# A change to a kernel

A Trainium2 kernel in raw Bass. Each change is traced through the code before it is run; then its result is given, and at the end why.

## The inputs

From the reference program:

~~~python
kernel_name = 'mk_metaformer_d1_conv_nchw384_r2_8828d5'
~~~

The reference program's inputs, by name, type and shape:

~~~text
x: float32 [1, 192, 128, 128]
L0_conv_spatial_interaction: float32 [1, 1, 128, 128]
L0_conv_ln_w: float32 [192]
L0_conv_ln_b: float32 [192]
L0_conv_w_qkv: float32 [576, 192]
L0_conv_w_dw: float32 [576, 1, 3, 3]
L0_conv_w_proj: float32 [192, 192]
L0_conv_temperature: float32 [8, 1, 1]
L0_ffn_gate_w: float32 [192, 4]
L0_ffn_gate_b: float32 [4]
L0_ffn_w1: float32 [4, 192, 768]
L0_ffn_b1: float32 [4, 768]
L0_ffn_w2: float32 [4, 768, 192]
L0_ffn_b2: float32 [4, 192]
~~~

## The kernel

This version passes the check below. Parts that the changes do not touch are left out, as marked.

~~~python
import concourse.bass as bass
from concourse import mybir
from contextlib import ExitStack
FP32 = mybir.dt.float32
F32R = mybir.dt.float32r
ALU = mybir.AluOpType
ACT = mybir.ActivationFunctionType
AX = mybir.AxisListType.X
C = 192
H = W = 128
ROWS = 4
TOK = ROWS * W
NB = H // ROWS
CA = 128
CB = C - CA
# ... lines 16 to 18 left out
E = 4
HID = 4 * C
CH = HID // 128
NCH = E * CH
LAG = 2
ZT = [(0, 128), (128, 128), (256, 128), (384, G2), (480, G2)]
QK = 3
KX = 3
PE_TAPS = [0, 1, 2]
# ... lines 28 to 31 left out
class Step:
# ... lines 33 to 50 left out
    def within(self, lo, hi):
        return not self.static or lo <= self.val <= hi
def wait(eng, sem, value):
    if isinstance(value, int) and value <= 0:
        return
    eng.wait_ge(sem, value)
# ... lines 57 to 65 left out
def build(nc, x, spat, ln_w, ln_b, w_qkv, w_dw, w_proj, temperature, gate_w, gate_b, w1, b1, w2, b2, out):
    top = ExitStack()
    with top:
        def sb(stack, name, shape, dt=FP32):
            return stack.enter_context(nc.sbuf_tensor(name, shape, dt))
        def sem(name):
            return top.enter_context(nc.semaphore(name))
# ... lines 73 to 78 left out
        ident = sb(top, "ident", [128, 128])
        w1_ah = sb(top, "w1_ah", [CA, NCH * 128], F32R)
        w1_al = sb(top, "w1_al", [CA, NCH * 128], F32R)
        w1_ch = sb(top, "w1_ch", [128, NCH * 128], F32R)
# ... lines 83 to 91 stand in the diff
        mt = sb(top, "mt", [G2, 2, C])
        xh_a = sb(top, "xh_a", [CA, 2, TOK], F32R)
        xl_a = sb(top, "xl_a", [CA, 2, TOK], F32R)
        x_c = sb(top, "x_c", [128, 2, TOK], F32R)
        tn = sb(top, "tn", [128, ROWS, 2 * 128])
        xtok = sb(top, "xtok", [128, 2, ROWS, C])
        stat = sb(top, "stat", [128, 2, ROWS, 6])
        mv = sb(top, "mv", [128, 2, ROWS, 2])
# ... lines 100 to 105 left out
        with p1:
# ... lines 107 to 146 left out
            ld_w = sem("ld_w")
            ld_zero = sem("ld_zero")
            ld_x = [sem("ld_x0"), sem("ld_x1")]
            ld_s = [sem("ld_s0"), sem("ld_s1")]
            st_xt = [sem("st_xt0"), sem("st_xt1")]
            st_v = sem("st_v")
            ld_e = sem("ld_e")
            e_hi, e_lo = sem("e_hi"), sem("e_lo")
            const = sem("const")
            su_v, su_t, su_a = sem("su_v"), sem("su_t"), sem("su_a")
            xt_t, xt_a = sem("xt_t"), sem("xt_a")
            stats = sem("stats")
            r_link, r_ok = sem("r_link"), sem("r_ok")
            tn_ok, tn_dup = sem("tn_ok"), sem("tn_dup")
            ac_t = sem("ac_t")
            hi_ok, lo_ok = sem("hi_ok"), sem("lo_ok")
            z_t, z_a = sem("z_t"), sem("z_a")
            carry = sem("carry")
            dw_t, dw_l = sem("dw_t"), [sem(f"dw_l{ct}") for ct in range(QK)]
            qs_ok, sq_ok = sem("qs_ok"), sem("sq_ok")
            q_t, q_a, gr_t = sem("q_t"), sem("q_a"), sem("gr_t")
            row_z = sem("row_z")
            at_v, at_t, at_a, at_p = sem("at_v"), sem("at_t"), sem("at_a"), sem("at_p")
            FIRST, LAST, LO, HI = -2, NB + 2, 3, NB - 6
            def slots(n):
                if n.static and n.val == 0:
                    return 1, ROWS
                if n.static and n.val == NB:
                    return 0, 1
# ... lines 176 to 182 stand in the diff
                    if b.within(0, NB - 1):
                        wait(sp, xt_t, b.val - 1)
                        cols = bass.ds(b.val * TOK, TOK)
                        sp.dma_start(xc_a[:, b.par, :], x_view[0:CA, cols]).then_inc(ld_x[b.par], 16)
                        sp.dma_start(xc_b[:, b.par, :], x_view[CA:C, cols]).then_inc(ld_x[b.par], 16)
                n_w = [0]
                def load_w(dst, src):
                    n_w[0] += 1
                    sp.dma_start(dst, src).then_inc(ld_w, 16)
                load_x(Step(0, 0))
                for ct, (o, m) in enumerate(ZT):
                    load_w(wn[0:m, ct, :], w_qkv[o:o + m, :])
                load_w(lnw_bb[:, :], ln_w.rearrange("(a c) -> a c", a=1).to_broadcast([128, C]))
                load_w(lnb_bb[:, :], ln_b.rearrange("(a c) -> a c", a=1).to_broadcast([128, C]))
                dw_rows = w_dw.rearrange("o a y x -> o (a y x)")
                load_w(wdw[:, :, :], dw_rows[0:QK * 128, :].rearrange("(t p) k -> p t k", p=128))
                load_w(wdw_v[:, :, :], dw_rows[2 * C:3 * C, :].rearrange("(t p) k -> p t k", p=G2))
# ... lines 200 to 218 stand in the diff
                w2_rows = w2.rearrange("e (m p) d -> p (e m) d", p=128)
                def stage_piece(n):
                    wait(sp, e_lo, n)
                    if n == 0:
                        dst = stage[:, :].rearrange("p (e h) -> p e h", e=E)
                        sp.dma_start(dst, w1_rows[0:CA]).then_inc(ld_e, 32)
                    elif n == 1:
                        for o in (0, CB):
                            dst = stage[o:o + CB, :].rearrange("p (e h) -> p e h", e=E)
                            sp.dma_start(dst, w1_rows[CA:C]).then_inc(ld_e, 16)
                    else:
                        k = NCH // 2
                        dst = stage[:, 0:k * C].rearrange("p (m d) -> p m d", d=C)
                        sp.dma_start(dst, w2_rows[:, (n - 2) * k:(n - 1) * k, :]).then_inc(ld_e, 32)
                def step(i):
                    load_x(i + 4)
                    b = i + 2
                    if b.within(0, NB - 1):
                        sp.wait_ge(xt_a, 2 * b.val + 2)
# ... lines 238 to 240 left out
                    if n.within(0, NB):
                        wait(sp, qs_ok, QK * (n.val - 1))
# ... lines 243 to 247 left out
                    if i.within(0, NB - 1):
                        sp.wait_ge(z_a, 5 * i.val + 5)
# ... lines 250 to 253 left out
                steps(sp, step, FIRST, LAST, LO, HI)
                for n in range(1, 4):
                    stage_piece(n)
                sp.wait_ge(ld_zero, 32)
                for p in (0, 1):
                    sp.wait_ge(st_xt[p], 16 * NB // 2)
# ... lines 260 to 266 stand in the diff
                nc.gpsimd.memset(zwin[1][:, :, :, :], 0.0).then_inc(const, 1)
# ... lines 268 to 284 stand in the diff
                def step(i):
                    n = i - 1
                    if n.within(0, NB):
# ... lines 288 to 291 left out
                        for ct in range(QK):
                            pool.wait_ge(dw_l[ct], n_dve * (n.val + 1))
                            nc.gpsimd.tensor_tensor(qs[:, n.par, ct, lo:hi, :], acc[:, ct, lo:hi, :],
                                                    s_bc[:, n.par, lo:hi, :], ALU.mult).then_inc(qs_ok, 1)
                    b = i + 2
                    if b.within(0, NB - 1):
# ... lines 298 to 300 left out
                        base = links * b.val
                        def link(k, ins):
                            ins.then_inc(r_link, 1)
                            pool.wait_ge(r_link, base + k)
# ... lines 305 to 313 left out
                        nc.gpsimd.tensor_tensor(rstd[:, b.par, :], t[2], t[1], ALU.mult).then_inc(r_ok, 1)
# ... lines 315 to 322 left out
                nc.gpsimd.tensor_scalar(n2[:, 1, :], pw[:, 0, 0:QK], -1.0, 0.0, ALU.mult, ALU.add).then_inc(at_p, 1)
                pool.wait_ge(at_p, 1)
                nc.gpsimd.tensor_tensor(n2[:, 2, :], n2[:, 0, :], n2[:, 1, :], ALU.pow).then_inc(at_p, 1)
# ... lines 326 to 334 stand in the diff
                    nc.scalar.activation(wq_ch[:, o:o + m], zb[ct % 2][:, 128:128 + m], ACT.Copy).then_inc(su_a, 1)
                act.wait_ge(su_t, 11)
                nc.scalar.activation(s_tok[:, :], db[0][:, 0:128], ACT.Copy).then_inc(su_a, 1)
# ... lines 338 to 344 stand in the diff
                        c = ROWS * n.val - 1 + t
                        act.wait_ge(q_t, c + 1)
                        wait(act, gr_t, c - 1)
                        nc.scalar.activation(qk_tok[:, t % 2, :], qb[:, 0:2 * C], ACT.Copy).then_inc(q_a, 1)
# ... lines 349 to 363 left out
                def step(i):
                    if i.within(0, NB - 1):
                        act.wait_ge(ac_t, 2 * i.val + 1)
                        wait(act, z_t, 5 * i.val)
                        nc.scalar.activation(xh_a[:, 0, :], tp[0][:, :], ACT.Copy).then_inc(hi_ok, 1)
                        act.wait_ge(ac_t, 2 * i.val + 2)
                        nc.scalar.activation(x_c[:, 0, :], tp[1][:, :], ACT.Copy).then_inc(hi_ok, 1)
# ... lines 371 to 411 left out
                for n in range(4):
# ... lines 413 to 418 left out
                    nc.scalar.activation(dst, src, ACT.Copy).then_inc(e_hi, 1)
                act.wait_ge(at_t, 1)
                nc.scalar.activation(rn_row[:, :], db[0][0:QK, 0:128], ACT.Copy).then_inc(at_a, 1)
                act.wait_ge(at_t, 2)
                nc.scalar.activation(rb[:, :], db[1][0:G2, 0:2 * C], ACT.Copy).then_inc(at_a, 1)
                act.wait_ge(at_v, 12)
                for g in (0, 1):
                    nc.scalar.activation(attn[:, 2, g, :], attn[:, 1, g, :], ACT.Exp, bias=acol[:, 2, g:g + 1],
                                         accum_out=acol[:, 3, g:g + 1]).then_inc(at_a, 1)
# ... lines 428 to 431 left out
            def _(dve):
                dve.wait_ge(ld_w, 16 * N_LD_W)
                n_v = [0]
                def link(ins):
                    n_v[0] += 1
                    ins.then_inc(su_v, 1)
                    dve.wait_ge(su_v, n_v[0])
                for ct, (o, m) in enumerate(ZT):
                    nc.vector.tensor_tensor(wp[0:m, ct, 0:C], wn[0:m, ct, :], lnw_bb[0:m, :], ALU.mult)
# ... lines 441 to 455 stand in the diff
                    if n.within(0, NB - 1):
                        dve.wait_ge(z_a, 5 * n.val + QK)
                    wait(dve, carry, n.val)
                    if n.static and n.val == NB:
                        dve.wait_ge(row_z, 1)
                def tap(n, ct, k):
# ... lines 462 to 471 left out
                    nc.vector.scalar_tensor_tensor(
                        out=a, in0=zwin[n.par][:, ct, ky + lo:ky + hi, kx:kx + W],
                        scalar=wdw[:, ct, DVE_TAPS[k]:DVE_TAPS[k] + 1], in1=before, op0=ALU.mult, op1=ALU.add).then_inc(dw_l[ct], 1)
                def step(i):
                    if i.within(0, NB - 1):
                        dve.wait_ge(hi_ok, 2 * i.val + 1)
                        nc.vector.tensor_tensor(xl_a[:, 0, :], tp[0][:, :], xh_a[:, 0, :].bitcast(FP32), ALU.subtract).then_inc(lo_ok, 1)
# ... lines 479 to 510 left out
                    if b.within(0, NB - 1):
                        dve.wait_ge(su_v, n_v[0] + b.val + 1)
# ... lines 513 to 521 left out
                for n in range(4):
# ... lines 523 to 528 left out
                    nc.vector.tensor_tensor(dst, src, hi.bitcast(FP32), ALU.subtract).then_inc(e_lo, 1)
# ... lines 530 to 536 left out
                for g in (0, 1):
                    nc.vector.tensor_tensor(attn[:, 0, g, :], rb[:, G2 * g:G2 * g + G2], ident[0:G2, 0:G2], ALU.mult).then_inc(at_v, 1)
                dve.wait_ge(at_v, 5)
                nc.vector.reduce_sum(acol[:, 0, :], attn[:, 0, :, :], AX).then_inc(at_v, 1)
                dve.wait_ge(at_v, 6)
# ... lines 542 to 548 stand in the diff
                dve.wait_ge(at_v, 9)
                nc.vector.tensor_tensor(attn[:, 1, :, :].rearrange("p g c -> p (g c)"), attn[:, 0, :, :].rearrange("p g c -> p (g c)"),
                                        mask[:, :, :, :].rearrange("p g h c -> p (g h c)"), ALU.add).then_inc(at_v, 1)
# ... lines 552 to 554 left out
                nc.vector.tensor_scalar(acol[:, 2, :], acol[:, 4, :], -1.0, None, ALU.mult).then_inc(at_v, 1)
                dve.wait_ge(at_a, 4)
                nc.vector.reciprocal(acol[:, 5, :], acol[:, 3, :]).then_inc(at_v, 1)
                dve.wait_ge(at_v, 13)
                for g in (0, 1):
# ... lines 560 to 570 stand in the diff
                for g in (0, 1):
# ... lines 572 to 580 stand in the diff
                        if n.within(0, NB - 1):
                            pe.wait_ge(z_a, 5 * n.val + QK)
                        wait(pe, carry, n.val)
# ... lines 584 to 618 left out
                def z(i, ct):
# ... lines 620 to 625 left out
                    ops = [(wq_ah, xh_a), (wq_al, xh_a), (wq_ah, xl_a), (wq_ch, x_c), (wq_cl, x_c)]
# ... lines 627 to 629 left out
                def step(i):
# ... lines 631 to 674 left out
                    if i.within(0, NB - 1):
                        for ct in range(1, 5):
                            z(i, ct)
                steps(pe, step, FIRST, LAST, LO, HI)
# ... lines 679 to 685 stand in the diff
                pe.wait_ge(at_v, 15)
                for g in (0, 1):
                    last = nc.tensor.matmul(db[0][0:G2, g * C:g * C + C], attn[:, 3, g, :], wpt[:, g, :], start=True, stop=True)
                last.then_inc(at_t, 1)
        p2 = ExitStack()
        with p2:
            vwin = sb(p2, "vwin", [G2, 2, 2, 6, W + 2])
            vd = sb(p2, "vd", [G2, 2, ROWS, W])
            y_acc = sb(p2, "y_acc", [128, 2, ROWS, 2 * C])
            hf = sb(p2, "hf", [128, 3, TOK])
            hh = sb(p2, "hh", [128, 3, TOK], F32R)
            hl = sb(p2, "hl", [128, 3, TOK], F32R)
            fin = sb(p2, "fin", [128, ROWS, C])
            fin_a = sb(p2, "fin_a", [CA, TOK])
            fin_b = sb(p2, "fin_b", [CB, TOK])
            sc = sb(p2, "sc", [128, 8, ROWS, E])
            cmp_ = sb(p2, "cmp", [128, 4, ROWS, E, E])
            col = sb(p2, "col", [128, 6, ROWS])
# ... lines 704 to 711 stand in the diff
            c2 = sem("c2")
            ld_xt = [sem("ld_xt0"), sem("ld_xt1")]
            ld_v = [sem("ld_v0"), sem("ld_v1")]
            st_out = sem("st_out")
# ... lines 716 to 731 stand in the diff
                done = (E * s.val + e) * (CH - 1 + ROWS) + m + 1
                return done + (ROWS - 1 if t is None else t) if m == CH - 1 else done
            def buffer_free(eng, i, k):
                old = (i, k - 3) if k >= 3 else (i - 1, k - 3 + NCH)
                if old[0].within(0, NB - 1):
                    eng.wait_ge(y_t, second_done(*old))
            blk = p2.enter_context(nc.Block())
            @blk.sync
            def _(sp):
                def load(b):
                    if not b.within(0, NB - 1):
                        return
                    wait(sp, x1_ok, ROWS * (b.val - 1))
                    sp.dma_start(xtok[:, b.par, :, :], xtok_dram[bass.ds(b.val * ROWS, ROWS), :, :].rearrange("r p c -> p r c"))\
                        .then_inc(ld_xt[b.par], 16)
# ... lines 747 to 760 stand in the diff
                sp.wait_ge(st_out, 32 * NB)
            @blk.gpsimd
            def _(pool):
# ... lines 764 to 780 stand in the diff
                        pool.wait_ge(r2_l, b.val + 1)
                        nc.gpsimd.tensor_tensor(rstd[:, 0, :], small[:, 4, :], pw[:, 0, :], ALU.pow).then_inc(r2_ok, 1)
                        pool.wait_ge(g_v, GATE_V * b.val + 3)
                        nc.gpsimd.tensor_tensor(sc[:, 2, :, :], e_base[:, :, :], sc[:, 1, :, :], ALU.pow).then_inc(g_p, 1)
                steps(pool, step, FIRST2, LAST2, LO2, HI2)
            @blk.scalar
            def _(act):
                def chunk(i, k):
# ... lines 789 to 794 left out
                    nc.scalar.activation(hh[:, k % 3, :], hf[:, k % 3, :], ACT.Copy).then_inc(hh_ok, 1)
                def step(i):
                    cur, nxt, old = i.within(0, NB - 1), (i + 1).within(0, NB - 1), (i - 1).within(0, NB - 1)
# ... lines 798 to 826 stand in the diff
                            wait(act, l1, NCH * (b.val - 1))
                            nc.scalar.activation(xh_a[:, b.par, :], mb[0][:, :], ACT.Copy).then_inc(hi2, 1)
                            act.wait_ge(ac2, 2 * b.val + 2)
                            nc.scalar.activation(x_c[:, b.par, :], mb[1][:, :], ACT.Copy).then_inc(hi2, 1)
                steps(act, step, FIRST2, LAST2, LO2, HI2)
            @blk.vector
            def _(dve):
                def tap(b, n):
# ... lines 835 to 840 left out
                    if k == 0:
                        ins = nc.vector.tensor_scalar(vd[:, g, :, :], src, wdw_v[:, g, 0:1], None, ALU.mult)
                    else:
                        dve.wait_ge(vd_l, 18 * b.val + n)
                        ins = nc.vector.scalar_tensor_tensor(out=vd[:, g, :, :], in0=src, scalar=wdw_v[:, g, k:k + 1],
                                                             in1=vd[:, g, :, :], op0=ALU.mult, op1=ALU.add)
                    ins.then_inc(vd_l, 1)
                def expert_sum(s, e):
# ... lines 849 to 855 stand in the diff
                    for t in range(ROWS):
# ... lines 857 to 866 stand in the diff
                    dve.wait_ge(g_v, base + 2)
                    wait(dve, gm_ok, b.val)
                    nc.vector.tensor_tensor(sc[:, 1, :, :], sc[:, 0, :, :], col[:, 0, :, None].to_broadcast([128, ROWS, E]),
                                            ALU.subtract).then_inc(g_v, 1)
                def gate_2(b):
                    p = sc[:, 2, :, :]
                    other = p[:, :, None, :].to_broadcast([128, ROWS, E, E])
                    own = p[:, :, :, None].to_broadcast([128, ROWS, E, E])
                    dve.wait_ge(g_p, b.val + 1)
                    nc.vector.tensor_tensor(cmp_[:, 0], other, own, ALU.is_gt).then_inc(g_l, 1)
                    nc.vector.tensor_tensor(cmp_[:, 1], other, own, ALU.is_equal).then_inc(g_l, 1)
                    nc.vector.reduce_sum(col[:, 1, :], p, AX).then_inc(g_l, 1)
                    yield
                    dve.wait_ge(g_l, GATE_L * b.val + 2)
                    nc.vector.tensor_tensor(cmp_[:, 2], cmp_[:, 1], tri[:, :, :, :], ALU.mult).then_inc(g_l, 1)
                    yield
                    dve.wait_ge(g_l, GATE_L * b.val + 4)
                    nc.vector.tensor_tensor(cmp_[:, 3], cmp_[:, 2], cmp_[:, 0], ALU.add).then_inc(g_l, 1)
                    yield
                    dve.wait_ge(g_l, GATE_L * b.val + 5)
                    nc.vector.reduce_sum(sc[:, 3, :, :], cmp_[:, 3], AX).then_inc(g_l, 1)
                    yield
                    dve.wait_ge(g_l, GATE_L * b.val + 6)
                    nc.vector.scalar_tensor_tensor(out=sc[:, 4, :, :], in0=sc[:, 3, :, :], scalar=1.5, in1=p,
                                                   op0=ALU.is_lt, op1=ALU.mult).then_inc(g_l, 1)
                    yield
                    dve.wait_ge(g_l, GATE_L * b.val + 7)
                    nc.vector.reduce_sum(col[:, 2, :], sc[:, 4, :, :], AX).then_inc(g_l, 1)
                    yield
                    dve.wait_ge(g_l, GATE_L * b.val + 8)
                    nc.vector.scalar_tensor_tensor(out=col[:, 3, :], in0=col[:, 1, :], scalar=EPS_GATE, in1=col[:, 2, :],
                                                   op0=ALU.mult, op1=ALU.add).then_inc(g_l, 1)
                    yield
                    dve.wait_ge(g_l, GATE_L * b.val + 9)
                    nc.vector.reciprocal(col[:, 4, :], col[:, 3, :]).then_inc(g_l, 1)
# ... lines 902 to 913 stand in the diff
                        if m == 0 and e > 0 and cur:
                            expert_sum(i, e - 1)
                        if k == LAG - 1 and old:
                            expert_sum(i - 1, E - 1)
                        if cur:
                            c = NCH * i.val + k
# ... lines 920 to 926 left out
                        if nxt:
# ... lines 928 to 930 left out
                            if k == X1_AT:
                                dve.wait_ge(ld_xt[b.par], 16 * b.half + 16)
                                wait(dve, fin_ok, b.val - 1)
                                for t in range(ROWS):
                                    dve.wait_ge(co_t, 2 * b.val + t // 2 + 1)
                                    nc.vector.scalar_tensor_tensor(
                                        out=y_acc[:, b.par, t, 0:C], in0=mb[t // 2][:, t % 2 * C:t % 2 * C + C],
                                        scalar=s_tok[:, bass.ds(b.val * ROWS + t, 1)], in1=xtok[:, b.par, t, :],
                                        op0=ALU.mult, op1=ALU.add).then_inc(x1_ok, 1)
# ... lines 940 to 948 left out
                            if k == TN_AT:
                                dve.wait_ge(r2_ok, b.val + 1)
                                wait(dve, ac2, 2 * b.val)
                                for t in range(ROWS):
# ... lines 953 to 958 stand in the diff
                                nc.vector.tensor_tensor(x_c[CB:128, b.par, :], mb[1][CB:128, :], x_c[CB:128, b.par, :].bitcast(FP32), ALU.subtract)\
# ... lines 960 to 966 stand in the diff
                def first(i, k):
                    c = NCH * i.val + k
                    if k == 0:
                        pe.wait_ge(lo2, 2 * i.val + 2)
                    wait(pe, gelu, c - 1)
                    ops = [(w1_ah, xh_a), (w1_al, xh_a), (w1_ah, xl_a), (w1_ch, x_c), (w1_cl, x_c)]
                    for n, (w, v) in enumerate(ops):
                        last = nc.tensor.matmul(lb[k % 2][:, :], w[:, k * 128:k * 128 + 128], v[:, i.par, :], start=(n == 0), stop=(n == 4))
                    last.then_inc(l1, 1)
                def second(s, k):
                    c = NCH * s.val + k
                    e, m = divmod(k, CH)
                    ex = E * s.val + e
                    pe.wait_ge(hl_ok, c + 1)
                    for t in range(ROWS):
                        if m == 0:
                            wait(pe, y_v, 4 * (ex - 1) + t + 1)
                        cols = slice(t * 128, t * 128 + 128)
                        nc.tensor.matmul(yb[t][:, 0:2 * C], hh[:, k % 3, cols], w2_hl[:, k, :], start=(m == 0), stop=False, skip_group_check=True)
                        last = nc.tensor.matmul(yb[t][:, 0:C], hl[:, k % 3, cols], w2_hl[:, k, 0:C], start=False, stop=(m == CH - 1), skip_group_check=True)
                        if t == ROWS - 1 or m == CH - 1:
                            last.then_inc(y_t, 1)
                def step(i):
                    cur, nxt, old = i.within(0, NB - 1), (i + 1).within(0, NB - 1), (i - 1).within(0, NB - 1)
# ... lines 991 to 1036 stand in the diff
                            for h in (0, 1):
                                pe.wait_ge((tn2, tn2_dup)[h], b.val + 1)
# ... lines 1039 to 1058 stand in the diff
        "L0_conv_w_proj", "L0_conv_temperature", "L0_ffn_gate_w", "L0_ffn_gate_b", "L0_ffn_w1", "L0_ffn_b1",
        "L0_ffn_w2", "L0_ffn_b2"]
def kernel(**inputs):
# ... lines 1062 to 1075 left out
~~~

## The check

Each version is built for the chip and then run in the instruction-level simulator with its race detector on. The run must end, and the outputs must be finite and agree with the reference within bounds. A version can fail by a data race, a semaphore race, a deadlock, NaN or inf, wrong values, a read of memory that it has not written, or a refusal by the build. The simulator fills memory that was never written with NaN and refuses most reads of bytes that still belong to an earlier tile.

## Change 1, to the kernel above

~~~diff
--- before.py
+++ after.py
@@ -83,9 +83,6 @@
         w1_cl = sb(top, "w1_cl", [128, NCH * 128], F32R)
         w2_hl = sb(top, "w2_hl", [128, NCH, 2 * C], F32R)
         b1_col = sb(top, "b1_col", [128, NCH])
-        b2_row = sb(top, "b2_row", [E, C])
-        gate_raw = sb(top, "gate_raw", [128, 2, E])
-        gate_r = sb(top, "gate_r", [128, 4, 128], F32R)
         gate_bb = sb(top, "gate_bb", [128, E])
         wdw_v = sb(top, "wdw_v", [G2, 2, 9])
         s_tok = sb(top, "s_tok", [128, H])
@@ -176,7 +173,7 @@
                 return 0, ROWS
             n_dve = len(DVE_TAPS)
             blk = p1.enter_context(nc.Block())
-            N_LD_W = 26
+            N_LD_W = 22
             @blk.sync
             def _(sp):
                 def load_x(b):
@@ -200,19 +197,15 @@
                 load_w(s_rows[:, :], s_view)
                 load_w(wpr[:, 0, :], w_proj[0:CA, :])
                 load_w(wpr[0:CB, 1, :], w_proj[CA:C, :])
-                load_w(gate_raw[:, 0, :], gate_w[0:CA, :])
-                load_w(gate_raw[0:CB, 1, :], gate_w[CA:C, :])
-                load_w(gate_raw[CB:128, 1, :], gate_w[CA:C, :])
                 load_w(gate_bb[:, :], gate_b.rearrange("(a c) -> a c", a=1).to_broadcast([128, E]))
                 for h in range(HEADS):
                     load_w(temp[HD * (h % 4):HD * (h % 4) + HD, h // 4:h // 4 + 1],
                            temperature[h:h + 1, :, 0].to_broadcast([HD, 1]))
-                load_w(b2_row[:, :], b2)
                 with nc.allow_non_contiguous_dma(reason="24 columns of biases, once"):
                     load_w(b1_col[:, :], b1.rearrange("e (m p) -> p (e m)", p=128))
                 assert n_w[0] == N_LD_W, n_w
                 load_x(Step(0, 1))
-                sp.wait_ge(const, 8)
+                sp.wait_ge(const, 7)
                 sp.dma_start(v_view[:, :, 0, :], zero[:, 0, :, :]).then_inc(ld_zero, 16)
                 sp.dma_start(v_view[:, :, H + 1, :], zero[:, 1, :, :]).then_inc(ld_zero, 16)
                 w1_rows = w1.rearrange("e c h -> c e h")
@@ -260,7 +253,6 @@
                 sp.wait_ge(st_v, 16 * NB)
             @blk.gpsimd
             def _(pool):
-                nc.gpsimd.memset(gate_r[:, :, :].bitcast(FP32), 0.0).then_inc(const, 1)
                 nc.gpsimd.memset(ident[:, :], 0.0).then_inc(const, 1)
                 nc.gpsimd.memset(zero[:, :, :, :], 0.0).then_inc(const, 1)
                 nc.gpsimd.memset(zwin[0][:, :, :, :], 0.0).then_inc(const, 1)
@@ -268,17 +260,17 @@
                 nc.gpsimd.memset(pw[:, 0, :], -0.5).then_inc(const, 1)
                 nc.gpsimd.memset(pw[:, 1, :], EPS_C).then_inc(const, 1)
                 nc.gpsimd.memset(pw[:, 2, :], EPS_LN).then_inc(const, 1)
-                pool.wait_ge(const, 8)
+                pool.wait_ge(const, 7)
                 nc.gpsimd.affine_select(out=ident[:, :], in_=ident[:, :], compare_op=ALU.not_equal, fill=1.0,
                                         base=0, pattern=[[-1, 128]], channel_multiplier=1).then_inc(const, 1)
                 nc.gpsimd.memset(sel[:, :, :], 0.0).then_inc(const, 1)
                 nc.gpsimd.memset(mask[:, :, :, :], 0.0).then_inc(const, 1)
-                pool.wait_ge(const, 11)
+                pool.wait_ge(const, 10)
                 nc.gpsimd.affine_select(out=sel[:, :, :], in_=sel[:, :, :], compare_op=ALU.not_equal, fill=1.0,
                                         base=0, pattern=[[-1, QK], [0, G2]], channel_multiplier=1).then_inc(const, 1)
                 nc.gpsimd.affine_select(out=mask[:, :, :, :], in_=mask[:, :, :, :], compare_op=ALU.is_ge, fill=NEG,
                                         base=0, pattern=[[0, 2], [-HD, E], [0, HD]], channel_multiplier=1).then_inc(const, 1)
-                pool.wait_ge(const, 13)
+                pool.wait_ge(const, 12)
                 nc.gpsimd.affine_select(out=mask[:, :, :, :], in_=mask[:, :, :, :], compare_op=ALU.is_ge, fill=NEG,
                                         base=HD - 1, pattern=[[0, 2], [HD, E], [0, HD]], channel_multiplier=-1).then_inc(const, 1)
                 links = 5
@@ -326,9 +318,6 @@
             @blk.scalar
             def _(act):
                 act.wait_ge(ld_w, 16 * N_LD_W)
-                act.wait_ge(const, 1)
-                nc.scalar.activation(gate_r[:, 0, 0:E], gate_raw[:, 0, :], ACT.Copy).then_inc(su_a, 1)
-                nc.scalar.activation(gate_r[:, 2, 0:E], gate_raw[:, 1, :], ACT.Copy).then_inc(su_a, 1)
                 for ct, (o, m) in enumerate(ZT):
                     act.wait_ge(su_t, 2 * ct + 2)
                     nc.scalar.activation(wq_ah[:, o:o + m], zb[ct % 2][:, 0:m], ACT.Copy).then_inc(su_a, 1)
@@ -338,7 +327,7 @@
                 act.wait_ge(su_t, 12)
                 nc.scalar.activation(wpt[:, :, :], db[1][0:G2, 0:2 * C].rearrange("p (g o) -> p g o", g=2), ACT.Copy)\
                     .then_inc(su_a, 1)
-                act.wait_ge(const, 8)
+                act.wait_ge(const, 7)
                 def copy_q(n, t):
                     lo, hi = slots(n)
                     if lo <= t < hi:
@@ -441,15 +430,12 @@
                     nc.vector.tensor_tensor(wp[0:m, ct, C:256], wn[0:m, ct, CA:C], lnw_bb[0:m, CA:C], ALU.mult)
                     link(nc.vector.tensor_tensor(wtmp[0:m, :], wn[0:m, ct, :], lnb_bb[0:m, :], ALU.mult))
                     link(nc.vector.reduce_sum(bz[0:m, ct:ct + 1], wtmp[0:m, :], AX))
-                dve.wait_ge(su_a, 2)
-                link(nc.vector.tensor_tensor(gate_r[:, 1, 0:E], gate_raw[:, 0, :], gate_r[:, 0, 0:E].bitcast(FP32), ALU.subtract))
-                link(nc.vector.tensor_tensor(gate_r[:, 3, 0:E], gate_raw[:, 1, :], gate_r[:, 2, 0:E].bitcast(FP32), ALU.subtract))
-                dve.wait_ge(const, 9)
+                dve.wait_ge(const, 8)
                 for ct in range(QK):
                     for k, tap in enumerate(PE_TAPS):
                         link(nc.vector.tensor_scalar(diag[:, ct, k, :], ident[:, :], wdw[:, ct, tap:tap + 1], None, ALU.mult))
                 for ct, (o, m) in enumerate(ZT):
-                    dve.wait_ge(su_a, 2 * ct + 4)
+                    dve.wait_ge(su_a, 2 * ct + 2)
                     link(nc.vector.tensor_tensor(wq_al[:, o:o + m], zb[ct % 2][:, 0:m], wq_ah[:, o:o + m].bitcast(FP32), ALU.subtract))
                     link(nc.vector.tensor_tensor(wq_cl[:, o:o + m], zb[ct % 2][:, 128:128 + m], wq_ch[:, o:o + m].bitcast(FP32), ALU.subtract))
                 def window_ready(n):
@@ -542,7 +528,7 @@
                 nc.vector.tensor_tensor(acol[:, 1, :], acol[:, 0, :], temp[:, :], ALU.mult).then_inc(at_v, 1)
                 dve.wait_ge(at_v, 7)
                 dve.wait_ge(gr_t, H)
-                dve.wait_ge(const, 14)
+                dve.wait_ge(const, 13)
                 for g in (0, 1):
                     nc.vector.scalar_tensor_tensor(out=attn[:, 0, g, :], in0=gb[0:G2, G2 * g:G2 * g + G2], scalar=acol[:, 1, g:g + 1],
                                                    in1=rb[:, C + G2 * g:C + G2 * g + G2], op0=ALU.mult, op1=ALU.mult).then_inc(at_v, 1)
@@ -560,11 +546,11 @@
                     nc.vector.tensor_scalar(attn[:, 3, g, :], attn[:, 2, g, :], acol[:, 5, g:g + 1], None, ALU.mult).then_inc(at_v, 1)
             @blk.tensor
             def _(pe):
-                pe.wait_ge(const, 9)
+                pe.wait_ge(const, 8)
                 for ct, (o, m) in enumerate(ZT):
                     pe.wait_ge(su_v, 2 * ct + 2)
                     if ct >= 2:
-                        pe.wait_ge(su_v, 10 + 2 + QK * len(PE_TAPS) + 2 * (ct - 1))
+                        pe.wait_ge(su_v, 10 + QK * len(PE_TAPS) + 2 * (ct - 1))
                     nc.tensor.transpose(zb[ct % 2][:, 0:m], wp[0:m, ct, 0:CA], ident[0:m, 0:m]).then_inc(su_t, 1)
                     nc.tensor.transpose(zb[ct % 2][:, 128:128 + m], wp[0:m, ct, CA:256], ident[0:m, 0:m]).then_inc(su_t, 1)
                 nc.tensor.transpose(db[0][:, 0:128], s_rows[:, :], ident[:, :]).then_inc(su_t, 1)
@@ -572,9 +558,9 @@
                     nc.tensor.transpose(db[1][0:G2, g * C:g * C + CA], wpr[:, 0, G2 * g:G2 * g + G2], ident[:, :])
                     last = nc.tensor.transpose(db[1][0:G2, g * C + CA:g * C + C], wpr[0:CB, 1, G2 * g:G2 * g + G2], ident[0:CB, 0:CB])
                 last.then_inc(su_t, 1)
-                n_su_v = 10 + 2 + QK * len(PE_TAPS) + 10
+                n_su_v = 10 + QK * len(PE_TAPS) + 10
                 pe.wait_ge(su_v, n_su_v)
-                pe.wait_ge(su_a, 14)
+                pe.wait_ge(su_a, 12)
                 def dw(n, ct):
                     lo, hi = slots(n)
                     if ct == 0:
@@ -679,7 +665,7 @@
                 pe.wait_ge(at_v, 3)
                 nc.tensor.transpose(db[0][0:QK, 0:128], n2[:, 1, :], ident[:, :]).then_inc(at_t, 1)
                 pe.wait_ge(at_a, 1)
-                pe.wait_ge(const, 13)
+                pe.wait_ge(const, 12)
                 for ct in range(QK):
                     last = nc.tensor.matmul(db[1][0:G2, ct * 128:ct * 128 + 128], sel[:, ct, :], rn_row[:, :], start=True, stop=True)
                 last.then_inc(at_t, 1)
@@ -704,8 +690,14 @@
             tri = sb(p2, "tri", [128, ROWS, E, E])
             e_base = sb(p2, "e_base", [128, ROWS, E])
             gm = sb(p2, "gm", [128, 2, ROWS, E])
-            gmt = sb(p2, "gmt", [E, TOK])
-            sc_row = sb(p2, "sc_row", [E, TOK])
+            gate_bc = sb(p2, "gate_bc", [128, C, E])
+            b2_bc = sb(p2, "b2_bc", [128, E, C])
+            score = sb(p2, "score", [128, ROWS, E])
+            prods = sb(p2, "prods", [128, 4, C])
+            b2_p = sb(p2, "b2_p", [128, E, C])
+            b2_q = sb(p2, "b2_q", [128, 2, C])
+            zcol = sb(p2, "zcol", [128, 1])
+            b2_s = sb(p2, "b2_s", [128, ROWS, C])
             lb = banks[0:2]
             yb = banks[2:6]
             mb = banks[6:8]
@@ -716,16 +708,17 @@
             vd_l, vd_ok = sem("vd_l"), sem("vd_ok")
             co_t = sem("co_t")
             x1_ok, bn_l, mv2, r2_l, r2_ok, tn2, tn2_dup, ac2 = (sem(s) for s in ("x1_ok", "bn_l", "mv2", "r2_l", "r2_ok", "tn2", "tn2_dup", "ac2"))
-            hi2, lo2, g_t, g_a, g_v, g_p, g_l, gm_ok = (sem(s) for s in ("hi2", "lo2", "g_t", "g_a", "g_v", "g_p", "g_l", "gm_ok"))
-            gt_t, gt_a, b2_t, b2_a = (sem(s) for s in ("gt_t", "gt_a", "b2_t", "b2_a"))
+            hi2, lo2, sc_l, g_v, g_p, g_l, gm_ok = (sem(s) for s in ("hi2", "lo2", "sc_l", "g_v", "g_p", "g_l", "gm_ok"))
+            ld_g, b2_l, ylo_ok, fin_l = (sem(s) for s in ("ld_g", "b2_l", "ylo_ok", "fin_l"))
             l1, gelu, hh_ok, hl_ok, y_t, y_v = (sem(s) for s in ("l1", "gelu", "hh_ok", "hl_ok", "y_t", "y_v"))
             fin_ok, ot_t, ot_a = sem("fin_ok"), sem("ot_t"), sem("ot_a")
-            FIRST2, LAST2, LO2, HI2 = -1, NB, 1, NB - 4
-            GATE_AT = {2: 4, 3: 5}
-            TAPS_AT = {0: 1, 3: 1, 4: 2, 5: 2, 6: 1, 8: 1, 9: 2, 10: 2, 11: 2, 12: 1, 14: 2, 15: 1}
+            FIRST2, LAST2, LO2, HI2 = -1, NB + 1, 2, NB - 3
+            GATE_AT = {3: 4, 4: 5}
+            TAPS_AT = {0: 2, 2: 2, 3: 1, 4: 1, 5: 2, 6: 2, 8: 2, 9: 2, 10: 2, 11: 2}
             assert sum(TAPS_AT.values()) == 18
-            PROJ_AT, X1_AT, TN_AT, AC_AT, HI_AT, LO_AT, SCORE_AT, SCORE_TR_AT, GATE1_AT = 16, 16, 18, 19, 19, 20, 21, 22, 23
-            GT_AT, B2_AT, B2C_AT, OUT_AT, OUTC_AT = 4, 5, 6, 8, 9
+            PROJ_AT, X1_AT, TN_AT, TN_DUP_AT, AC_AT, HI_AT, LO_AT, GATE1_AT = 14, 15, 17, 18, 20, 20, 21, 22
+            SCORE_AT = {18: 4, 19: 4, 20: 4, 21: 4}
+            OUT_AT, OUTC_AT, PROJ0_AT = 2, 2, 8
             GATE_V, GATE_L = 3, 10
             def second_done(s, k, t=None):
                 e, m = divmod(k, CH)
@@ -747,14 +740,18 @@
                     for g in (0, 1):
                         sp.dma_start(vwin[:, b.par, g, :, 1:W + 1], v_view[:, g, bass.ds(b.val * ROWS, 6), :]).then_inc(ld_v[b.par], 16)
                 def step(i):
-                    load(i + 2)
-                    b = i - 1
+                    b = i - 2
                     if b.within(0, NB - 1):
                         cols = bass.ds(b.val * TOK, TOK)
                         sp.wait_ge(ot_a, 2 * b.val + 1)
                         sp.dma_start(out_view[0:CA, cols], fin_a[:, :]).then_inc(st_out, 16)
                         sp.wait_ge(ot_a, 2 * b.val + 2)
                         sp.dma_start(out_view[CA:C, cols], fin_b[:, :]).then_inc(st_out, 16)
+                    load(i + 2)
+                sp.dma_start(gate_bc[:, :, :].rearrange("p c e -> p (c e)"),
+                             gate_w.rearrange("c e -> (c e)").rearrange("(a n) -> a n", a=1).to_broadcast([128, C * E])).then_inc(ld_g, 16)
+                sp.dma_start(b2_bc[:, :, :].rearrange("p e c -> p (e c)"),
+                             b2.rearrange("e c -> (e c)").rearrange("(a n) -> a n", a=1).to_broadcast([128, E * C])).then_inc(ld_g, 16)
                 sp.wait_ge(c2, 1)
                 load(Step(0, 0))
                 steps(sp, step, FIRST2, LAST2, LO2, HI2)
@@ -764,17 +761,36 @@
                 nc.gpsimd.memset(vwin[:, :, :, :, :], 0.0).then_inc(c2, 1)
                 nc.gpsimd.memset(tri[:, :, :, :], 1.0).then_inc(c2, 1)
                 nc.gpsimd.memset(e_base[:, :, :], E_BASE).then_inc(c2, 1)
-                pool.wait_ge(c2, 3)
+                nc.gpsimd.memset(zcol[:, :], 0.0).then_inc(c2, 1)
+                pool.wait_ge(c2, 4)
                 nc.gpsimd.affine_select(out=tri[:, :, :, :], in_=tri[:, :, :, :], compare_op=ALU.is_gt, fill=0.0,
                                         base=0, pattern=[[0, ROWS], [1, E], [-1, E]], channel_multiplier=0).then_inc(c2, 1)
+                pool.wait_ge(ld_g, 32)
                 def step(i):
                     b = i - 1
                     if b.within(0, NB - 1):
                         pool.wait_ge(y_v, 4 * E * b.val + 4 * E)
                         wait(pool, ot_t, 2 * b.val)
                         nc.gpsimd.tensor_tensor(fin[:, :, :], y_acc[:, b.par, :, 0:C], y_acc[:, b.par, :, C:2 * C], ALU.add)\
-                            .then_inc(fin_ok, 1)
+                            .then_inc(fin_l, 1)
+                        pool.wait_ge(fin_l, b.val + 1)
+                        nc.gpsimd.tensor_tensor(fin[:, :, :], fin[:, :, :], b2_s[:, :, :], ALU.add).then_inc(fin_ok, 1)
+                        pool.wait_ge(fin_ok, b.val + 1)
                     b = i + 1
+                    if b.within(0, NB - 1):
+                        zeros = zcol[:, :, None].to_broadcast([128, ROWS, C])
+                        nc.gpsimd.tensor_tensor(y_acc[:, b.par, :, C:2 * C], zeros, zeros, ALU.add).then_inc(ylo_ok, 1)
+                    if i.within(0, NB - 1):
+                        pool.wait_ge(gm_ok, i.val + 1)
+                        for t in range(ROWS):
+                            base = 3 * (ROWS * i.val + t)
+                            nc.gpsimd.tensor_tensor(b2_p[:, :, :], b2_bc[:, :, :], gm[:, i.par, t, :, None].to_broadcast([128, E, C]),
+                                                    ALU.mult).then_inc(b2_l, 1)
+                            pool.wait_ge(b2_l, base + 1)
+                            nc.gpsimd.tensor_tensor(b2_q[:, :, :], b2_p[:, 0:2, :], b2_p[:, 2:4, :], ALU.add).then_inc(b2_l, 1)
+                            pool.wait_ge(b2_l, base + 2)
+                            nc.gpsimd.tensor_tensor(b2_s[:, t, :], b2_q[:, 0, :], b2_q[:, 1, :], ALU.add).then_inc(b2_l, 1)
+                            pool.wait_ge(b2_l, base + 3)
                     if b.within(0, NB - 1):
                         pool.wait_ge(mv2, b.val + 1)
                         nc.gpsimd.tensor_tensor(small[:, 4, :], mv[:, 0, :, 1], pw[:, 2, :], ALU.add).then_inc(r2_l, 1)
@@ -798,29 +814,16 @@
                     for k in range(NCH):
                         if cur:
                             chunk(i, k)
-                        if k == GT_AT and cur:
-                            act.wait_ge(gt_t, i.val + 1)
-                            wait(act, b2_t, 2 * i.val)
-                            nc.scalar.activation(gmt[:, :], mb[0][0:E, :], ACT.Copy).then_inc(gt_a, 1)
-                        if k == B2C_AT and cur:
-                            for h in (0, 1):
-                                act.wait_ge(b2_t, 2 * i.val + h + 1)
-                                wait(act, fin_ok, i.val - 1)
-                                nc.scalar.activation(y_acc[:, i.par, 2 * h:2 * h + 2, C:2 * C],
-                                                     mb[h][:, 0:2 * C].rearrange("p (t c) -> p t c", c=C), ACT.Copy).then_inc(b2_a, 1)
-                        if k == OUTC_AT and old:
-                            b = i - 1
+                        b = i - 2
+                        if k == OUTC_AT and b.within(0, NB - 1):
                             act.wait_ge(ot_t, 2 * b.val + 1)
                             wait(act, st_out, 32 * b.val)
                             nc.scalar.activation(fin_a[:, :], mb[0][:, :], ACT.Copy).then_inc(ot_a, 1)
                             act.wait_ge(ot_t, 2 * b.val + 2)
                             nc.scalar.activation(fin_b[:, :], mb[1][0:CB, :], ACT.Copy).then_inc(ot_a, 1)
-                        if k == TN_AT and nxt:
+                        if k == TN_DUP_AT and nxt:
                             act.wait_ge(tn2, i.val + 2)
                             nc.scalar.activation(tn[:, :, C:256], tn[:, :, CA:C], ACT.Copy).then_inc(tn2_dup, 1)
-                        if k == SCORE_AT and nxt:
-                            act.wait_ge(g_t, 2 * (i + 1).val + 1)
-                            nc.scalar.activation(sc_row[:, :], mb[0][0:E, :], ACT.Copy).then_inc(g_a, 1)
                         if k == HI_AT and nxt:
                             b = i + 1
                             act.wait_ge(ac2, 2 * b.val + 1)
@@ -849,7 +852,7 @@
                     ex = E * s.val + e
                     if e == 0:
                         dve.wait_ge(gm_ok, s.val + 1)
-                        dve.wait_ge(b2_a, 2 * s.val + 2)
+                        dve.wait_ge(ylo_ok, s.val + 1)
                         dve.wait_ge(x1_ok, ROWS * s.val + ROWS)
                     else:
                         dve.wait_ge(y_v, 4 * ex)
@@ -857,10 +860,17 @@
                         dve.wait_ge(y_t, second_done(s, CH * e + CH - 1, t))
                         nc.vector.scalar_tensor_tensor(out=y_acc[:, s.par, t, :], in0=yb[t][:, 0:2 * C], scalar=gm[:, s.par, t, e:e + 1],
                                                        in1=y_acc[:, s.par, t, :], op0=ALU.mult, op1=ALU.add).then_inc(y_v, 1)
+                def score_part(b, n):
+                    t, e = divmod(n, E)
+                    if n == 0:
+                        dve.wait_ge(tn2, b.val + 1)
+                    wait(dve, sc_l, ROWS * E * b.val + n - 3)
+                    nc.vector.scalar_tensor_tensor(out=prods[:, n % 4, :], in0=tn[:, t, 0:C], scalar=1.0, in1=gate_bc[:, :, e],
+                                                   op0=ALU.mult, op1=ALU.mult, accum_out=score[:, t, e:e + 1]).then_inc(sc_l, 1)
                 def gate_1(b):
                     base = GATE_V * b.val
-                    dve.wait_ge(g_t, 2 * b.val + 2)
-                    nc.vector.tensor_tensor(sc[:, 0, :, :], mb[1][:, 0:ROWS * E].rearrange("p (t e) -> p t e", e=E),
+                    dve.wait_ge(sc_l, ROWS * E * (b.val + 1))
+                    nc.vector.tensor_tensor(sc[:, 0, :, :], score[:, :, :],
                                             gate_bb[:, None, :].to_broadcast([128, ROWS, E]), ALU.add).then_inc(g_v, 1)
                     dve.wait_ge(g_v, base + 1)
                     nc.vector.tensor_reduce(out=col[:, 0, :], in_=sc[:, 0, :, :], axis=AX, op=ALU.max).then_inc(g_v, 1)
@@ -902,12 +912,13 @@
                     yield
                     dve.wait_ge(g_l, GATE_L * b.val + 10)
                     wait(dve, y_v, 4 * E * (b.val - 1))
+                    wait(dve, fin_ok, b.val - 1)
                     nc.vector.tensor_tensor(gm[:, b.par, :, :], sc[:, 4, :, :], col[:, 4, :, None].to_broadcast([128, ROWS, E]),
                                             ALU.mult).then_inc(gm_ok, 1)
                     yield
                 def step(i):
                     cur, nxt, old = i.within(0, NB - 1), (i + 1).within(0, NB - 1), (i - 1).within(0, NB - 1)
-                    taps = 0
+                    taps = scored = 0
                     gate = gate_2(i)
                     for k in range(NCH):
                         e, m = divmod(k + 1 - LAG, CH)
@@ -953,6 +964,9 @@
                                     last = nc.vector.tensor_scalar(tn[:, t, 0:C], y_acc[:, b.par, t, 0:C], mv[:, 0, t, 0:1],
                                                                    rstd[:, 0, t:t + 1], ALU.subtract, ALU.mult)
                                 last.then_inc(tn2, 1)
+                            for _ in range(SCORE_AT.get(k, 0)):
+                                score_part(b, scored)
+                                scored += 1
                             if k == LO_AT:
                                 dve.wait_ge(hi2, 2 * b.val + 2)
                                 nc.vector.tensor_tensor(xl_a[:, b.par, :], mb[0][:, :], xh_a[:, b.par, :].bitcast(FP32), ALU.subtract).then_inc(lo2, 1)
@@ -960,7 +974,8 @@
                                     .then_inc(lo2, 1)
                             if k == GATE1_AT:
                                 gate_1(b)
-                dve.wait_ge(c2, 4)
+                dve.wait_ge(c2, 5)
+                dve.wait_ge(ld_g, 32)
                 steps(dve, step, FIRST2, LAST2, LO2, HI2)
             @blk.tensor
             def _(pe):
@@ -991,46 +1006,24 @@
                     for k in range(NCH):
                         if cur:
                             first(i, k)
-                        if k < LAG:
-                            if old:
-                                second(i - 1, NCH - LAG + k)
-                        elif cur:
-                            second(i, k - LAG)
-                        if cur and k == GT_AT:
-                            pe.wait_ge(gm_ok, i.val + 1)
-                            for t in range(ROWS):
-                                last = nc.tensor.transpose(mb[0][0:E, t * 128:t * 128 + 128], gm[:, i.par, t, :], ident[:, :])
-                            last.then_inc(gt_t, 1)
-                        if cur and k == B2_AT:
-                            pe.wait_ge(gt_a, i.val + 1)
-                            for t in range(ROWS):
-                                last = nc.tensor.matmul(mb[t // 2][:, t % 2 * C:t % 2 * C + C], gmt[:, t * 128:t * 128 + 128], b2_row[:, :],
-                                                        start=True, stop=True)
-                                if t % 2:
-                                    last.then_inc(b2_t, 1)
-                        if old and k == OUT_AT:
-                            b = i - 1
+                        b = i - 2
+                        if k == OUT_AT and b.within(0, NB - 1):
                             pe.wait_ge(fin_ok, b.val + 1)
-                            if cur:
-                                pe.wait_ge(b2_a, 2 * i.val + 2)
                             for t in range(ROWS):
                                 last = nc.tensor.transpose(mb[0][:, t * 128:t * 128 + 128], fin[:, t, 0:CA], ident[:, :])
                             last.then_inc(ot_t, 1)
                             for t in range(ROWS):
                                 last = nc.tensor.transpose(mb[1][0:CB, t * 128:t * 128 + 128], fin[:, t, CA:C], ident[:, :])
                             last.then_inc(ot_t, 1)
-                        if nxt and k == PROJ_AT:
-                            b = i + 1
-                            pe.wait_ge(vd_l, 18 * b.val + 18)
-                            if old:
-                                pe.wait_ge(ot_a, 2 * (i - 1).val + 2)
-                            elif cur:
-                                pe.wait_ge(b2_a, 2 * i.val + 2)
+                        if nxt and k in (PROJ0_AT, PROJ_AT):
+                            b, g = i + 1, int(k == PROJ_AT)
+                            pe.wait_ge(vd_l, 18 * b.val + 9 * g + 9)
+                            if (i - 2).within(0, NB - 1):
+                                pe.wait_ge(ot_a, 2 * (i - 2).val + 2)
                             for t in range(ROWS):
-                                for g in (0, 1):
-                                    last = nc.tensor.matmul(mb[t // 2][:, t % 2 * C:t % 2 * C + C], vd[:, g, t, :], mt[:, g, :],
-                                                            start=(g == 0), stop=(g == 1))
-                                if t % 2:
+                                last = nc.tensor.matmul(mb[t // 2][:, t % 2 * C:t % 2 * C + C], vd[:, g, t, :], mt[:, g, :],
+                                                        start=(g == 0 and t % 2 == 0), stop=(g == 1), skip_group_check=True)
+                                if g == 1 and t % 2:
                                     last.then_inc(co_t, 1)
                         if nxt and k == AC_AT:
                             b = i + 1
@@ -1039,20 +1032,11 @@
                                 for t in range(ROWS):
                                     last = nc.tensor.transpose(mb[h][:, t * 128:t * 128 + 128], tn[:, t, h * 128:h * 128 + 128], ident[:, :])
                                 last.then_inc(ac2, 1)
-                        if nxt and k == SCORE_AT:
-                            b = i + 1
-                            pe.wait_ge(lo2, 2 * b.val + 2)
-                            ops = [(xh_a, 0), (xh_a, 1), (xl_a, 0), (x_c, 2), (x_c, 3)]
-                            for n, (v, w) in enumerate(ops):
-                                last = nc.tensor.matmul(mb[0][:, :], gate_r[:, w, :], v[:, b.par, :], start=(n == 0), stop=(n == 4))
-                            last.then_inc(g_t, 1)
-                        if nxt and k == SCORE_TR_AT:
-                            b = i + 1
-                            pe.wait_ge(g_a, b.val + 1)
-                            for t in range(ROWS):
-                                last = nc.tensor.matmul(mb[1][:, t * E:t * E + E], sc_row[:, t * 128:t * 128 + 128], ident[0:E, 0:E],
-                                                        start=True, stop=True)
-                            last.then_inc(g_t, 1)
+                        if k < LAG:
+                            if old:
+                                second(i - 1, NCH - LAG + k)
+                        elif cur:
+                            second(i, k - LAG)
                 steps(pe, step, FIRST2, LAST2, LO2, HI2)
     return nc
 _INS = ["x", "L0_conv_spatial_interaction", "L0_conv_ln_w", "L0_conv_ln_b", "L0_conv_w_qkv", "L0_conv_w_dw",
~~~

### Trace

1. Hunks in order.
 - Tiles: `b2_row`, `gate_raw`, `gate_r` go.
 - `N_LD_W` 26 to 22, four `load_w` calls out.
 - Every `const` wait drops by one with the `gate_r` memset; `su_a` waits drop by 2, `su_v` bases by 2.
 - Phase 2 tiles: `gmt`, `sc_row` replaced by `gate_bc`, `b2_bc`, `score`, `prods`, `b2_p`, `b2_q`, `zcol`, `b2_s`; new semaphores `sc_l`, `ld_g`, `b2_l`, `ylo_ok`, `fin_l`.
 - Steps run to `LAST2 = NB + 1`; slot constants change.
 - sync: stores move to `b = i - 2`, ahead of `load(i + 2)`; two broadcast loads.
 - gpsimd: zeroes the low half of `y_acc`, forms `b2_s`, adds it to `fin`.
 - scalar: output copies from `mb[0]`, `mb[1]` for `i - 2`; the `gmt`, `b2_a`, `sc_row` copies go; `tn` duplicate at 18.
 - vector: `score_part`, new waits for `expert_sum`, `gate_1` and `gm`.
 - tensor: gate and b2 matmuls go; OUT for `i - 2`; projection split at k = 8 and 14; `second` moves to the end of a slot.

2. Setup counts. Removed loads are three of `gate_raw` and one of `b2_row`: 26 - 4 = 22. `const` now counts ident, zero, two zwin, three pw = 7; ident's select is 8, sel and mask memsets 10, two selects 12, the last 13. Each altered wait matches. `su_a`: two per ct give 10, then `s_tok` 11, `wpt` 12, equal to `pe.wait_ge(su_a, 12)`. `su_v`: 10 + 9 + 10 = 29 as coded. These agree.

3. Space. New tiles per partition: 3072 each for `gate_bc`, `b2_bc`, `prods`, `b2_p`, `b2_s`, 1536 for `b2_q`, under 100 for the rest; about 7 KiB is freed. Growth is near 10 KiB; the printed large tiles come to under 190 KiB, with some declarations left out. Nothing printed points at a refusal.

4. Split projection. Does `start=(g == 0 and t % 2 == 0)` lose a column half? In `mb[0]`, t = 0 starts and clears the bank's bits, writing columns 0:192; t = 1 has no start, finds clear bits at 192:384 and overwrites. The g = 1 matmuls add at k = 14. The Trainium skill's PSUM page gives exactly this rule for groups in disjoint columns of one bank. Between k = 8 and 14 no other instruction touches `mb`. `co_t` still rises twice per block, at g = 1, t = 1 and 3. By k = 6 ten taps are issued, covering the wait for `18*b + 9`; the lines deriving (g, k) from n are left out.

5. Scores and b2. DVE scores after `tn2`; four `prods` slots with `sc_l` waits at n - 3 keep overwrites ordered; `gate_1` waits 16*(b+1). `gate_bc` and `b2_bc` are filled before `ld_g` reaches 32, which both users await. `b2_s` is written in pool step i, after `gm_ok` i+1, and read in step i+1 by the `fin` add. The next `b2_s` write follows `pool.wait_ge(fin_ok, b.val + 1)`. `gm` is overwritten only after `fin_ok` b - 1, so pool's read two blocks earlier is closed. `y_acc` low half for block i+1 is zeroed after `fin` of block i-1 has been read and awaited. GpSimd touches no PSUM here.

6. Could the pool queue lock? Step i waits `y_v` of block i-1 (vector, k = 1) and `ot_t` 2*(i-1), the OUT transposes of block i-2 at PE k = 2. These need `fin_ok` i-1, from pool step i-1. Then `gm_ok` i+1 comes from vector slots 3 and 4, which need `g_p` from pool step i-1. Then `mv2` follows X1 at k = 15. SP stores i-2 before loading i+2, used in step i+1. No cycle appears.

7. Reuse of `mb` in ordinary steps. ACT reads block i-2 at k = 2; PE next writes at k = 8 after `pe.wait_ge(ot_a, 2 * (i - 2).val + 2)`. DVE's last read of `mb` for block i, at LO, closes before OUT in step i because `first(i, 0)` waits `lo2` 2*i + 2.

8. Reuse in the drain, where `nxt` is false. NB = 32.
 - Step 31: OUT for block 29, ACT copies it. No projection follows, hence no `ot_a` wait. Step 32 OUT writes `mb[0]` for block 30. Is the block 29 copy closed? `first(31, 5)` onward waits `gelu`, counting ACT's chunks issued after the k = 2 copies; so it closes through ACT's FIFO order, which the PSUM page states. The body of `chunk` is partly left out, but the gelu wait in `first` is the ordinary ACT-to-PE path.
 - Step 32: `cur` is false. PE runs `second(31, 22)`, `second(31, 23)`, then OUT for block 30. ACT runs no chunk; its copies wait `ot_t` 61 and 62 and `st_out` 960.
 - Step 33: PE OUT for block 31. Its only wait is `pe.wait_ge(fin_ok, b.val + 1)`, value 32, followed by transposes into `mb[0]` and `mb[1]`.

9. Does `fin_ok` 32 follow ACT's copies of block 30? It comes from pool step 32: `y_v` 512, `ot_t` 62, `fin_l` 32. `y_v` 512 is DVE's last expert sum at k = 1, fed by `second(31, 23)`, fed by `hl_ok` from ACT's chunk through DVE in step 31, before the copies. `ot_t` 62 is PE's own transposes, which are what the copies wait for, not the copies' end. `b2_s` was formed in step 31. The copies' only increment is `ot_a`, and `ot_a` is awaited on SP and in the projection block guarded by `nxt`; step 33 has none. SP's `st_out` goes to ACT and to its own tail, not to PE or pool.

10. Could something else order it? These steps exceed `HI2 = 29`, which is where the steady range ends by its name; the body of `steps` is left out. On the printed lines, after `ot_t` 62, ACT's copies out of `mb[0]` and `mb[1]` and the chain pool `fin`, `fin_ok`, PE transposes into the same banks run in parallel. ACT can even be held by `st_out` 960, a DRAM store. The old version had one drain step, with step 31's chunks between its OUT passes; the extra `LAST2` step removed that cover. Same bytes, same bank, ACT read against PE write: unordered.

11. Forecast weighing: counts, PSUM accumulation and pool order hold. The missing order between block 30's ACT copies and block 31's OUT transposes is met only at the end, yet present on every schedule as an unordered pair. Timing would often favour ACT, so values might still come out right, but a race detector working from waits should report a data race on `mb`.

Verdict before the run: it fails with a data race (chance of passing: 17 in 100).

### Result

The version failed with a data race.

~~~text
PsumBankConflict: PSUM bank conflict (core 0): PE WRITE(bank6) and the earlier Activation READ(bank6) both use PSUM bank 6, partitions 0-31, and nothing orders them: the earlier instruction is Activation instruction #2293 and engine PE is only synchronized with Activation instructions through #2292.
Prior Instruction I-5074 : ACT Activation wait:S[st_out]>=960 out=[dt.float32@fin_a_set:[[512, 128], [1, 512]]] in=[dt.float32@bank6_set:[[512, 128], [1, 512]], 0, 1, 0] func=ActivationFunctionType.Copy  update:S[ot_a]++1
Current Instruction I-9750 :  PE Matmult wait:S[fin_ok]>=32 out=[dt.float32@bank6_set:[[512, 128], [1, 128]]] in=[dt.float32@ident_set:[[128, 128], [1, 128]], dt.float32@fin_set:[[768, 128], [1, 128]]] start_tensor_calc=True stop_tensor_calc=True is_transpose=True tile_size=(128, 128) tile_position=(0, 0) 
~~~

## Trying a fix

Steps 8 to 10 found this fault: `st_out` 960 is 32 * 30, so Activation #2293 is block 30's `fin_a` copy, and PE's `fin_ok` 32 guards block 31's OUT. PE needs `ot_a` of every earlier block before OUT overwrites bank 6 or 7.

~~~diff
--- before.py
+++ after.py
@@ -1010,4 +1010,5 @@
                         if k == OUT_AT and b.within(0, NB - 1):
                             pe.wait_ge(fin_ok, b.val + 1)
+                            wait(pe, ot_a, 2 * b.val)
                             for t in range(ROWS):
                                 last = nc.tensor.transpose(mb[0][:, t * 128:t * 128 + 128], fin[:, t, 0:CA], ident[:, :])
~~~

Before OUT of block b, `ot_a` 2*b means both copies of block b - 1 have ended, for `mb[0]` and `mb[1]` alike. Those copies need only earlier transposes and stores, so no cycle forms; block 0 asks for 0. Step 32 gains the same direct cover. The reported conflict lies in the last OUT pass, so little code remains unchecked, though final values and stores could still reveal a hidden fault. Chance of passing: 92 in 100.

The patched version passed the check.

The run confirms that the added wait closes the conflict in both banks; the patched version was not run on a chip. It is a cure: in ordinary steps the projection's `ot_a` wait already asks for as much, so only the drain gains direct order. "Those copies need only earlier transposes and stores" is false: they also stand behind earlier ACT work in its queue, which closes no cycle.

## Why change 1 failed

By the Trainium skill's PSUM page, no two engines may access one PSUM bank and quadrant at once, so software must order them; on a chip an actual overlap raises an error and mostly gives the reader wrong data.

Before the change, OUT for block 31 ran in step 32. Block 30's copies stood at k = 9 of step 31, ahead of ACT's later chunks, whose results likely fed `fin_ok` through `y_v`.

The trace in hindsight. The forecast of a data race was right, and steps 8 to 10 hold and decide it. Recounted: 22 loads, `su_v` 29, `su_a` 12, ten taps by k = 6, growth near 10 KiB. Step 9's "fed by `hl_ok` from ACT's chunk" and step 8's `gelu` path rest on left-out lines. The patched version shows that the space, the split projection and the b2 path get through this check; it says nothing of a chip. No second fault was named.

To carry over. When a change delays an output pass by a step and lengthens the drain, recheck each reuse of a buffer, PSUM banks included, in the last steps, where guarded blocks no longer run: a producer's own semaphore (`ot_t`) does not show that the reader has finished (`ot_a`).
